# A change to a kernel

A Trainium2 kernel in raw Bass. Each change is traced through the code before it is run; then its result is given, and at the end why.

## The inputs

From the reference program:

~~~python
kernel_name = 'mk_decoder_preln_d2_seqx_r8_2d64e8'
~~~

The reference program's inputs, by name, type and shape:

~~~text
x: float32 [32, 64, 128]
ctx_512: float32 [32, 64, 64]
itok_BxS2xS_0_7: int32 [32, 64, 64]
L0_attn_wq: float32 [128, 128]
L0_attn_bq: float32 [128]
L0_attn_wk: float32 [128, 128]
L0_attn_bk: float32 [128]
L0_attn_wv: float32 [128, 128]
L0_attn_bv: float32 [128]
L0_attn_wo: float32 [128, 128]
L0_attn_bo: float32 [128]
L0_xattn_Wq: float32 [128, 1024]
L0_xattn_Wk: float32 [64, 1024]
L0_xattn_Wv: float32 [64, 1024]
L0_xattn_Wo: float32 [1024, 128]
L0_xattn_bo: float32 [128]
L0_ffn_W1: float32 [128, 32]
L0_ffn_b1: float32 [32]
L0_ffn_W2: float32 [32, 8]
L0_ffn_b2: float32 [8]
L0_ffn_Wa: float32 [8, 128, 512]
L0_ffn_Wb: float32 [8, 512, 128]
L1_attn_Wq: float32 [128, 128]
L1_attn_Wk: float32 [128, 128]
L1_attn_Wv: float32 [128, 128]
L1_attn_Wo: float32 [128, 128]
L1_attn_norm_w: float32 [16]
L1_xattn_proj_in: float32 [8, 256, 128]
L1_xattn_proj_out: float32 [8, 128, 256]
L1_ffn_Wr: float32 [128, 16]
L1_ffn_br: float32 [16]
L1_ffn_W1: float32 [16, 128, 512]
L1_ffn_W3: float32 [16, 128, 512]
L1_ffn_W2: float32 [16, 512, 128]
L1_ffn_gamma: float32 [16, 128]
L1_ffn_beta: float32 [16, 128]
~~~

## The kernel

This version passes the check below. Parts that the changes do not touch are left out, as marked.

~~~python
from contextlib import ExitStack
import numpy as np
import concourse.bass as bass
from concourse import mybir
from concourse.alu_op_type import AluOpType as ALU
ACT = mybir.ActivationFunctionType
AX = mybir.AxisListType
F32 = mybir.dt.float32
I32 = mybir.dt.int32
U32 = mybir.dt.uint32
B, S, D = 32, 64, 128
P = 128
T = B * S // P
EPS = 1e-5
H0, DH0 = 16, 8
HX, DX = 16, 64
CD = 64
JX = HX * CD // P
E0, F0, K0, R0 = 8, 512, 3, 32
H1, D1 = 8, 16
# ... lines 21 to 27 stand in the diff
        self.sem, self.base, self.per, self.unit, self.credit = sem, base, per, unit, credit
        self.item, self.k = None, 0
    def did(self, instruction, n):
        self.item, self.k = n, self.k + 1 if n == self.item else 1
# ... lines 32 to 37 stand in the diff
        return self, n, (self.per if k is None else k)
class Line(Signal):
    def __init__(self, sem, unit=1):
        super().__init__(sem, 0, 1, unit)
        self.count = 0
    def did(self, instruction):
        self.count += 1
        return super().did(instruction, Item(self.count - 1))
    def all(self):
        return self.at(Item(self.count - 1))
class Alternating:
    def __init__(self, even, odd):
        self.pair = even, odd
    def did(self, instruction, n):
        return self.pair[n.c % 2].did(instruction, n.half())
    def at(self, n):
        return self.pair[n.c % 2].at(n.half())
class Signals:
    def __init__(self, nc, ctx):
        self.nc, self.ctx, self.made, self.used = nc, ctx, {}, {}
    def new(self, count, per=1, unit=1, credit=0, queue="own"):
        kept = self.made.setdefault((unit, queue), [])
        k = self.used.setdefault((unit, queue), 0)
        if k == len(kept):
            kept.append([self.ctx.enter_context(self.nc.semaphore(f"{queue}_{unit}_{k}")), 0])
        self.used[(unit, queue)] = k + 1
        if credit:
            self.nc.vector.sem_inc(kept[k][0], credit * per * unit)
        base = kept[k][1] + credit * per * unit
        kept[k][1] = base + count * per * unit
        return Signal(kept[k][0], base, per, unit, credit)
    def alternating(self, count, per=1, queue="own"):
        return Alternating(self.new(-(-count // 2), per, 16, queue=queue), self.new(count // 2, per, 16, queue=queue))
    def recycle(self):
        self.used = {}
class Item:
    def __init__(self, c, i=None, scale=0):
        self.c, self.i, self.scale = c, i, scale
# ... lines 76 to 87 left out
    def times(self, a, b=0):
        return self.c * a + b if self.i is None else self.i * (self.scale * a) + (self.c * a + b)
def after(engine, *marks):
    latest = {}
    for signal, n, k in filter(None, marks):
        reached = n.c * signal.per + k
        if signal not in latest or reached > latest[signal][0]:
            latest[signal] = reached, n
    for signal, (reached, n) in latest.items():
        u = signal.unit
        engine.wait_ge(signal.sem, n.times(signal.per * u, (reached - n.c * signal.per) * u + signal.base))
def pipeline(nc, count, steps, lead=0):
    depth = max(lag for lag, _ in steps)
    def at(m, parity, low=0, high=None):
        for lag, step in steps:
            if high is None or low <= m.c - lag < high:
                step(m - lag, (parity - lag) % 2)
    start = depth + 2
    passes = max(0, count - start) // 2
    for m in range(start):
        at(Item(m), m % 2, 0, count)
    if passes:
        with nc.Fori(0, passes) as i:
            for u in range(2):
                at(Item(start + u, i, 2), (start + u) % 2)
    for m in range(start + 2 * passes, count + depth):
        at(Item(m), m % 2, 0, count)
# ... lines 115 to 122 stand in the diff
            return ctx.enter_context(nc.semaphore(name))
        def sb(name, shape, dt=F32, at=None):
            return (at or ctx).enter_context(nc.sbuf_tensor(name, shape, dt))
        def twice(name, shape, dt=F32, at=None):
            return [sb(f"{name}{u}", shape, dt, at) for u in range(2)]
        PE, DVE, ACTE, POOL, SP = nc.tensor, nc.vector, nc.scalar, nc.gpsimd, nc.sync
        v = nc.vector
        signals = Signals(nc, ctx)
        new = signals.new
        bank = [ctx.enter_context(nc.psum_tensor(f"bank{k}", [P, 512], F32)) for k in range(8)]
        pe_line, dve_line, act_line, pool_line, sp_line = (Line(sem(f"{n}_line")) for n in ("pe", "dve", "act", "pool", "sp"))
        spare = sem("spare")
        def apart(engine, *marks):
            after(engine, *marks)
            engine.sem_inc(spare)
        def stage_end(keep=False):
            ends = [line.did(engine.drain()) for engine, line in
                    ((PE, pe_line), (DVE, dve_line), (ACTE, act_line), (POOL, pool_line))]
            for engine in (PE, DVE, ACTE, POOL, SP):
                after(engine, *ends)
            if not keep:
                signals.recycle()
        def chain(*instructions):
            for make in instructions:
                done = dve_line.did(make())
                after(DVE, done)
            return done
        def fill(dst, value):
            after(POOL, pool_line.all() if pool_line.count else None)
            return pool_line.did(nc.gpsimd.memset(dst, value))
        def loads(name):
            return Line(sem(name), 16)
        def load(line, dst, src, queue=SP):
            return line.did(queue.dma_start(dst, src))
        def row(src, parts=P):
            return src.rearrange("(o n) -> o n", o=1).to_broadcast([parts, src.shape[0]])
        X = sb("X", [P, T, D])
# ... lines 160 to 166 stand in the diff
        o_tok, oT = twice("o_tok", [P, D]), twice("oT", [P, P])
# ... lines 168 to 174 stand in the diff
        assert 2 * E0 * F0 == E1 * F1
        w2e = narrow_mem[:].rearrange("p (e d) -> p e d", d=D)
        w13 = sb("w13", [P, E1, 2 * F1])
        wpi, wpo = sb("wpi", [P, EX, FX]), sb("wpo", [P, EX, FX // P, D])
        rw1, rw2, rb1, rb2 = sb("rw1", [P, R0]), sb("rw2", [R0, E0]), sb("rb1", [R0, 1]), sb("rb2", [B, E0])
        wqk1, wv1, wo1, nw1 = sb("wqk1", [P, 2, D]), sb("wv1", [P, D]), sb("wo1", [P, D]), sb("nw1", [P, 1])
        wr, br = sb("wr", [P, E1]), sb("br", [P, E1])
# ... lines 182 to 196 stand in the diff
            def moments(self, n, u, *ready):
                apart(DVE, *ready, self.normed.at(n - 2), self.stats.at(n - 2))
                self.stats.did(v.bn_stats(self.stat[u][:], X[:, n.times(1), :]), n)
# ... lines 200 to 202 left out
            def invert(self, n, u):
                after(DVE, self.stats.at(n, 2), self.root.at(n - 2))
                done = self.stats.did(v.tensor_scalar(self.ve[u][:], self.mv[u][:, 1:2], EPS, None, ALU.add), n)
                after(POOL, done, self.normed.at(n - 2))
                self.root.did(nc.gpsimd.tensor_tensor(self.rstd[u][:], self.ve[u][:], neghalf[:, 0:1], ALU.pow), n)
            def begin(self, n, u, *ready):
# ... lines 209 to 227 stand in the diff
        load(first_ld, wq0[:], a["L0_attn_wq"])
        load(first_ld, wkv0[:, 0:D], a["L0_attn_wk"])
        load(first_ld, wkv0[:, D:2 * D], a["L0_attn_wv"])
# ... lines 231 to 249 left out
        zeroed = fill(wvT[:], 0.0)
# ... lines 251 to 278 left out
        for engine in (PE, DVE, ACTE, POOL):
            after(engine, pool_line.all(), first_ld.all())
        norm = Norm(bank[0][:, 0:P], pool_step=lambda n, u, x, h: nc.gpsimd.tensor_tensor(x, x, bo0[:], ALU.add))
        made, q_read, biased, k_read, q_mapped, k_mapped = new(T, 2), new(T, 2), new(T), new(T, 2), new(T), new(T)
        sums_made, sums_masked, applied, divided = new(T, 2), new(T, 2), new(T), new(T, 3)
        o_turned, o_moved, projected, streamed = new(T), new(T), new(T), new(T)
# ... lines 285 to 359 left out
        if stages >= 2:
# ... lines 361 to 377 left out
            ZONE_LAG = 5
# ... lines 379 to 454 left out
            pipeline(nc, T, [(0, keys_load), (2, values_load), (3, cross_turn),
                             (1, lambda n, u: norm.finish(n, u, queried.at(n - 2))), (ZONE_LAG, zone_norm.finish),
                             (0, norm.moments), (4, lambda n, u: zone_norm.moments(n, u, streamed.at(n))),
                             (0, norm.gather), (4, zone_norm.gather), (0, norm.invert), (4, zone_norm.invert),
                             (2, cross_score), (2, cross_share), (3, cross_mix), (1, cross_query), (ZONE_LAG, zone_sum),
                             (3, cross_out)])
# ... lines 461 to 467 stand in the diff
            widened = new(total, chunks)
            by_act = new(total, chunks if gelu else chunks // 2, credit=back)
            by_dve = None if gelu else new(total, chunks // 2, credit=back)
            narrowed, streamed = new(total), new(total, G, credit=2)
            def widen(g, e, n):
                tokens = HT[:, bass.ds(g * G, G), :]
                for c in range(chunks):
# ... lines 475 to 478 left out
                    dst = hid[e % 2][:, c, :]
# ... lines 480 to 485 left out
            def narrow(g, e, n):
                after(PE, by_act.at(n), None if gelu else by_dve.at(n), streamed.at(n - 2))
                o = outs[e % 2]
                for j in range(G):
                    for c in range(chunks):
                        m = nc.tensor.matmul(o[:, j * P:(j + 1) * P], hid[e % 2][:, c, j * P:(j + 1) * P], w_down[:, e, c, :],
                                             start=(c == 0), stop=(c == chunks - 1))
                after(DVE, narrowed.did(m, n), streamed.at(n - 1))
                for j in range(G):
# ... lines 495 to 508 stand in the diff
        weight = sb("weight", [P, T, CD], at=w5)
        picked = sb("picked", [P, G, S], at=w5)
        gate = sb("gate", [P, T, EX], at=w5)
        load(g_ld, chosen[:], a["itok_tokens"].rearrange("(t p) k -> p t k", p=P))
        load(g_ld, weight[:], a["ctx_tokens"].rearrange("(t p) k -> p t k", p=P))
        if stages >= 3:
            w3 = ExitStack()
            sent, routes_ld = loads("routes_sent"), loads("routes_loaded")
            rh, prob, one = sb("rh", [R0, B], at=w3), sb("prob", [B, E0], at=w3), sb("one", [B, 1], at=w3)
            best, best_atf = sb("best", [B, 8], at=w3), sb("best_atf", [B, 8], at=w3)
            best_at = sb("best_at", [B, 8], U32, at=w3)
# ... lines 520 to 525 stand in the diff
            m = act_line.did(nc.scalar.activation(rh[:], bank[6][0:R0, 0:B], ACT.Tanh, bias=rb1[:, 0:1], scale=1.0 / S))
            after(PE, m)
            m = pe_line.did(nc.tensor.matmul(bank[7][0:B, 0:E0], rh[:], rw2[:], start=True, stop=True))
# ... lines 529 to 544 left out
            for k in range(K0):
                dst = zone_b if k == 0 else picked0
# ... lines 547 to 550 left out
            after(SP, m)
            load(sent, a["routes_w"], zone_b[:])
            after(SP, sent.all())
# ... lines 554 to 559 stand in the diff
            after(DVE, routes_ld.all())
            assert E0 == EX
            gates = new(T // G * E0, 2, credit=1)
            def make_gate(g, e, n):
                tiles = bass.ds(g * G, G)
# ... lines 565 to 571 left out
        if stages >= 4:
# ... lines 573 to 585 left out
            PER_BANK = 3
            norm = Norm(bank[0][:, 0:P], sharing=lambda n: ens_norm.moved.at(n - ENS_LAG))
            ens_norm = Norm(bank[0][:, P:2 * P], keep=HT, buffers=1, sharing=lambda n: norm.moved.at((n + (ENS_LAG - 1)).upto(T - 1)))
            ENS_LAG = 8
# ... lines 590 to 671 left out
            stage_end()
            w4.close()
# ... lines 674 to 893 stand in the diff
            if 3 <= stages < 5:
                w3.close()
# ... lines 896 to 899 left out
            after(SP, out_st.all())
def constants():
# ... lines 902 to 908 stand in the diff
    a["consts"] = constants()
    a["ctxT"] = np.ascontiguousarray(a["ctx_512"].transpose(0, 2, 1))
# ... lines 911 to 930 left out
~~~

## The check

Each version is built for the chip and then run in the instruction-level simulator with its race detector on. The run must end, and the outputs must be finite and agree with the reference within bounds. A version can fail by a data race, a semaphore race, a deadlock, NaN or inf, wrong values, a read of memory that it has not written, or a refusal by the build. The simulator fills memory that was never written with NaN and refuses most reads of bytes that still belong to an earlier tile. The race detector takes semaphore waits and drains, with what follows from them, as order. Queue order serves between TensorE's matmuls and transposes, except in the row-tile case below; on another engine it does not order a compute instruction's write after an earlier compute instruction's read, whatever the distance. It also counts as data races, when nothing orders them, two engines on one PSUM bank and 32-partition quadrant, reads included; two matmuls from different row tiles of one tiling mode into one bank and quadrant; and two Pool instructions in which different Q7 cores both read or both write the same 16 partitions, the cores being counted from each operand's start partition. A wait on an engine's compute instruction covers its earlier compute instructions. Most reads of SBUF or PSUM bytes last written under another tensor's name are refused, padding included.

## Change 1, to the kernel above

~~~diff
--- before.py
+++ after.py
@@ -21,7 +21,10 @@
 EX, FX = 8, 256
 E1, F1, K1 = 16, 512, 2
 SLOTS = (K1 * B * S + E1 * (P - 1)) // P + 1
-CONST_WIDTHS = [P, P + H0, H1, P, P, E1, SLOTS]
+CAP = T * P
+SPARE_ROW = E1 * CAP
+IDLE = K1 * B * S
+CONST_WIDTHS = [P, P + H0, H1, P, P, E1, SLOTS, E1, K1 * T, 1]
 G = 4
 class Signal:
     def __init__(self, sem, base, per=1, unit=1, credit=0):
@@ -32,6 +35,9 @@
         assert self.k <= self.per
         instruction.then_inc(self.sem, self.unit)
         return self.at(n, self.k)
+    def did_after(self, engine, n, *marks):
+        after(engine, *marks)
+        engine.sem_inc(self.sem, self.unit)
     def at(self, n, k=None):
         if n < -self.credit:
             return None
@@ -115,8 +121,8 @@
 def build(nc, a, out, stages=6):
     a = dict(a)
     a["routes_w"] = nc.dram_tensor("routes_w", (B, E0), F32, kind="Internal").ap()
-    for n in ("routed_rows", "expert_rows"):
-        a[n] = nc.dram_tensor(n, (SLOTS * P, D), F32, kind="Internal").ap()
+    a["routed_rows"] = nc.dram_tensor("routed_rows", (SPARE_ROW + P, D + 1), F32, kind="Internal").ap()
+    a["answers"] = nc.dram_tensor("answers", (IDLE + SLOTS * P, D), F32, kind="Internal").ap()
     ctx = ExitStack()
     with ctx:
         def sem(name):
@@ -160,7 +166,7 @@
         HT = sb("HT", [P, T, P])
         consts = sb("consts", [P, a["consts"].shape[1]])
         at = iter(np.cumsum([0] + CONST_WIDTHS).tolist())
-        ident, same_head0, head_of1, causal, before, ids, slot_start = (
+        ident, same_head0, head_of1, causal, before, ids, slot_start, first_rows, places_of, idle_place = (
             consts[:, c:c + w] for c, w in zip(at, CONST_WIDTHS))
         neghalf = sb("neghalf", [P, H1])
         hT = twice("hT", [P, P])
@@ -168,7 +174,6 @@
         norm_sets = [tuple(twice(f"{name}_{k}_", [P, w]) for name, w in (("h", D), ("stat", 6), ("mv", 2), ("ve", 1), ("rstd", 1)))
                      for k in range(2)]
         pooled = sb("pooled", [P, B])
-        lg = sb("lg", [P, T, E1])
         narrow_mem = sb("narrow_mem", [P, 2 * E0 * F0])
         wza = narrow_mem[:, 0:E0 * F0].rearrange("p (e f) -> p e f", e=E0)
         wzb = narrow_mem[:, E0 * F0:].rearrange("p (e c d) -> p e c d", e=E0, d=D)
@@ -182,15 +187,18 @@
         r_ld, a_ld, t_ld = loads("router_loaded"), loads("causal_weights_loaded"), loads("router1_loaded")
         first_ld, zones_ld, ens_ld = loads("first_loaded"), loads("zone_weights_loaded"), loads("ensemble_weights_loaded")
         experts_ld, narrow_ld = loads("expert_weights_loaded"), loads("expert_second_weights_loaded")
-        out_st = loads("stored")
+        out_st, padded = loads("stored"), loads("rows_padded")
         x_view = a["x"].rearrange("b s d -> (b s) d").rearrange("(t p) d -> p t d", p=P)
         load(first_ld, X[:], x_view)
         load(first_ld, consts[:], a["consts"])
         neghalf_set = fill(neghalf[:], -0.5)
         class Norm:
-            def __init__(self, turn_bank, keep=None, pool_step=None, count=T, buffers=0, sharing=None, credit=0):
-                self.turn, self.keep, self.pool_step, self.sharing = turn_bank, keep, pool_step, sharing or (lambda n: None)
-                self.h, self.stat, self.mv, self.ve, self.rstd = norm_sets[buffers]
+            def __init__(self, turn_bank, keep=None, pool_step=None, count=T, buffers=0, sharing=None, credit=0,
+                         h_of=None, hT_of=None):
+                self.turn, self.pool_step, self.sharing = turn_bank, pool_step, sharing or (lambda n: None)
+                self.hT_of = hT_of or (lambda n, u: hT[u][:] if keep is None else keep[:, n.times(1), :])
+                self.h_of = h_of or (lambda n, u: norm_sets[buffers][0][u][:])
+                _, self.stat, self.mv, self.ve, self.rstd = norm_sets[buffers]
                 self.stats, self.root, self.normed = new(count, 3, credit=credit), new(count, credit=credit), new(count, credit=credit)
                 self.turned, self.moved = new(count, credit=credit), new(count, credit=credit)
                 self.added = new(count, credit=credit) if pool_step else None
@@ -209,19 +217,18 @@
                 self.moments(n, u, *ready)
                 self.gather(n, u)
                 self.invert(n, u)
-            def finish(self, n, u, *read):
-                after(DVE, self.root.at(n), self.stats.at(n), self.turned.at(n - 2), self.added.at(n - 2) if self.added else None)
-                x, h = X[:, n.times(1), :], self.h[u]
-                normed = self.normed.did(v.tensor_scalar(h[:], x, self.mv[u][:, 0:1], self.rstd[u][:, 0:1],
+            def finish(self, n, u, *read, free=None):
+                after(DVE, free, self.root.at(n), self.stats.at(n), self.turned.at(n - 2), self.added.at(n - 2) if self.added else None)
+                x, h = X[:, n.times(1), :], self.h_of(n, u)
+                normed = self.normed.did(v.tensor_scalar(h, x, self.mv[u][:, 0:1], self.rstd[u][:, 0:1],
                                                          ALU.subtract, ALU.mult), n)
                 if self.added:
                     after(POOL, normed)
-                    self.added.did(self.pool_step(n, u, x, h[:]), n)
+                    self.added.did(self.pool_step(n, u, x, h), n)
                 after(PE, normed, self.moved.at(n - 1), self.sharing(n))
-                turned = self.turned.did(nc.tensor.transpose(self.turn, h[:], ident), n)
+                turned = self.turned.did(nc.tensor.transpose(self.turn, h, ident), n)
                 after(ACTE, turned, *read)
-                dst = hT[u][:] if self.keep is None else self.keep[:, n.times(1), :]
-                self.moved.did(nc.scalar.activation(dst, self.turn, ACT.Copy), n)
+                self.moved.did(nc.scalar.activation(self.hT_of(n, u), self.turn, ACT.Copy), n)
         w1 = ExitStack()
         wq0, wkv0, wo0 = sb("wq0", [P, D], at=w1), sb("wkv0", [P, 2 * D], at=w1), sb("wo0", [P, D], at=w1)
         bq0, bkv0, bo0 = sb("bq0", [P, 1], at=w1), sb("bkv0", [P, 2 * D], at=w1), sb("bo0", [P, D], at=w1)
@@ -461,7 +468,7 @@
             stage_end()
             w2.close()
         w1.close()
-        def experts(count, chunks, w_up, w_down, hid, gate, gelu, beside=None):
+        def experts(count, chunks, w_up, w_down, hid, gate, gelu, beside=None, behind=None):
             ups, outs = bank[0:4], bank[4:6]
             back = len(ups) // chunks
             total = T // G * count
@@ -495,14 +502,41 @@
                     x = X[:, g * G + j, :]
                     streamed.did(v.scalar_tensor_tensor(out=x, in0=o[:, j * P:(j + 1) * P], scalar=gate[:, g * G + j, e:e + 1],
                                                         in1=x, op0=ALU.mult, op1=ALU.add), n)
-            with nc.Fori(0, T // G) as g:
+            def group(g, item):
                 for e in range(count + 1):
                     if e < count:
-                        widen(g, e, Item(e, g, count))
+                        widen(g, e, item(e))
                     if e > 0:
-                        narrow(g, e - 1, Item(e - 1, g, count))
-                    if beside and e < count:
-                        beside(g, e, Item(e, g, count))
+                        narrow(g, e - 1, item(e - 1))
+                    if e < count:
+                        yield e
+            if behind is None:
+                with nc.Fori(0, T // G) as g:
+                    for e in group(g, lambda e: Item(e, g, count)):
+                        if beside:
+                            beside(g, e, Item(e, g, count))
+                return
+            for e in group(0, Item):
+                pass
+            with nc.Fori(0, T // G - 1) as i:
+                for e in group(i + 1, lambda e: Item(e + count, i, count)):
+                    behind(e, Item(0, i, 1), streamed.at(Item(count - 1, i, count)))
+            for e in range(count):
+                behind(e, Item(T // G - 1), streamed.at(Item(total - 1)))
+        rows = sb("rows", [P, G, K1, D + 1])
+        lg, eqs, both = sb("lg", [P, G, E1]), sb("eqs", [P, G, E1]), sb("both", [P, G, E1])
+        hots = [sb(f"hot{k}", [P, G, E1]) for k in range(K1)]
+        tops, rk = sb("tops", [P, K1, G]), sb("rk", [P, K1, G])
+        row_at = sb("row_at", [P, K1, G], U32)
+        place = sb("place", [P, G, E1])
+        shares = sb("shares", [P, K1, T])
+        next_row = sb("next_row", [P, E1])
+        rid, ones = sb("rid", [P, E1]), sb("ones", [P, P])
+        pad_row, hT4 = sb("pad_row", [P, D + 1]), sb("hT4", [P, G, P])
+        size, end, gap, size_i = sb("size", [1, E1]), sb("end", [1, E1]), sb("gap", [1, E1]), sb("size_i", [1, E1], I32)
+        past, past_gap = sb("past", [1, SLOTS, E1]), sb("past_gap", [1, SLOTS, E1])
+        slot_ef, slot_rf = sb("slot_ef", [1, SLOTS]), sb("slot_rf", [1, SLOTS])
+        slot_e, slot_row = sb("slot_e", [1, SLOTS], U32), sb("slot_row", [1, SLOTS], U32)
         w5 = ExitStack()
         g_ld = loads("gates_loaded")
         chosen = sb("chosen", [P, T, S], I32, at=w5)
@@ -520,6 +554,9 @@
             zone_b, picked0 = sb("zone_b", [B, E0], at=w3), sb("picked0", [B, E0], at=w3)
             zone_w = sb("zone_w", [P, T, E0], at=w3)
             ghid = twice("ghid", [P, F0 // P, G * P], at=w3)
+            zeroed = fill(pad_row[:], 0.0)
+            after(DVE, zeroed)
+            pad_made = chain(lambda: v.tensor_copy(pad_row[:, D:], idle_place))
             after(PE, r_ld.all())
             m = pe_line.did(nc.tensor.matmul(bank[6][0:R0, 0:B], rw1[:], pooled[:], start=True, stop=True))
             after(ACTE, m, r_ld.all())
@@ -554,6 +591,9 @@
             for g in range(2):
                 load(routes_ld, zone_w[g * S:(g + 1) * S, :, :],
                      a["routes_w"].rearrange("(o t g) k -> g o t k", o=1, g=2)[g].to_broadcast([S, T, E0]))
+            after(SP, pad_made)
+            load(padded, a["routed_rows"].rearrange("(j p) d -> p j d", p=P),
+                 pad_row[:].unsqueeze(1).to_broadcast([P, SPARE_ROW // P + 1, D + 1]))
         if stages >= 3:
             after(DVE, g_ld.all())
             after(PE, zones_ld.all())
@@ -674,220 +714,268 @@
         if stages >= 5:
             after(PE, ens_ld.all())
             nc.scalar.preload_act_table(ACT.Relu)
-            experts(EX, FX // P, wpi, wpo, [t[:, 0:FX // P, :] for t in ghid], gate, None)
+            GROUPS = T // G
+            norm = Norm(bank[7][:, 0:P], credit=2, h_of=lambda n, u: rows[:, n.c % G, 0, 0:D],
+                        hT_of=lambda n, u: hT4[:, n.c % G, :])
+            rows_sent = new(GROUPS, K1 * G, 16, queue="rows")
+            rows_free = new(GROUPS, credit=1)
+            scored, raised, ranked = new(GROUPS, credit=1), new(GROUPS, credit=1), new(GROUPS, credit=1)
+            copied = new(GROUPS, G, credit=1)
+            after(DVE, t_ld.all(), pool_line.all())
+            chain(lambda: v.tensor_scalar(rid[:], ids, -1.0, float(E1), ALU.mult, ALU.add),
+                  lambda: v.memset(ones[:], 1.0),
+                  lambda: v.tensor_copy(next_row[:], first_rows))
+            for engine in (PE, ACTE):
+                after(engine, t_ld.all(), dve_line.all())
+            over_t = lambda m: m.unsqueeze(2).to_broadcast([P, G, E1])
+            over_e = lambda m: m.unsqueeze(1).to_broadcast([P, G, E1])
+            logits = bank[6][:, 0:G * E1].rearrange("p (t e) -> p t e", t=G)
+            ranks = bank[6][:, G * E1:2 * G * E1].rearrange("p (t e) -> p t e", t=G)
+            totals = bank[6][:, 2 * G * E1:(2 * G + 1) * E1]
+            flat = lambda m: m.rearrange("p t e -> p (t e)")
+            def tiles_of(g):
+                return bass.ds(g.times(G), G)
+            def routing(g):
+                logit = [
+                    lambda: v.tensor_tensor(lg[:], logits, over_e(br[:]), ALU.add),
+                    lambda: v.tensor_reduce(rk[:, 0, :], lg[:], AX.X, ALU.max),
+                    lambda: v.tensor_tensor(lg[:], lg[:], over_t(rk[:, 0, :]), ALU.subtract)]
+                softmax = [
+                    lambda: v.tensor_reduce(rk[:, 0, :], lg[:], AX.X, ALU.add),
+                    lambda: v.reciprocal(rk[:, 0, :], rk[:, 0, :]),
+                    lambda: v.tensor_tensor(lg[:], lg[:], over_t(rk[:, 0, :]), ALU.mult)]
+                choices = []
+                for k in range(K1):
+                    choices += [
+                        lambda k=k: v.tensor_reduce(tops[:, k, :], lg[:], AX.X, ALU.max),
+                        lambda k=k: v.tensor_tensor(eqs[:], lg[:], over_t(tops[:, k, :]), ALU.is_equal),
+                        lambda: v.tensor_tensor(eqs[:], eqs[:], over_e(rid[:]), ALU.mult),
+                        lambda k=k: v.tensor_reduce(rk[:, k, :], eqs[:], AX.X, ALU.max),
+                        lambda k=k: v.tensor_tensor(hots[k][:], over_e(rid[:]), over_t(rk[:, k, :]), ALU.is_equal)]
+                    if k == 0:
+                        choices += [lambda: v.scalar_tensor_tensor(out=lg[:], in0=hots[0][:], scalar=-2.0, in1=lg[:],
+                                                                   op0=ALU.mult, op1=ALU.add)]
+                choices += [lambda: v.tensor_tensor(both[:], hots[0][:], hots[1][:], ALU.add)]
+                share = [
+                    lambda: v.tensor_tensor(rk[:, 0, :], tops[:, 0, :], tops[:, 1, :], ALU.add),
+                    lambda: v.reciprocal(rk[:, 0, :], rk[:, 0, :]),
+                    lambda: v.tensor_tensor(shares[:, :, tiles_of(g)], tops[:], rk[:, 0:1, :].to_broadcast([P, K1, G]), ALU.mult),
+                    lambda: v.tensor_copy(rows[:, :, :, D], places_of.rearrange("p (t k) -> p t k", k=K1)[:, tiles_of(g), :])]
+                placing = [
+                    lambda: v.tensor_tensor(place[:], ranks, over_e(next_row[:]), ALU.add),
+                    lambda: v.tensor_tensor(next_row[:], next_row[:], totals, ALU.add)]
+                for k in range(K1):
+                    placing += [
+                        lambda k=k: v.tensor_tensor(hots[k][:], hots[k][:], place[:], ALU.mult),
+                        lambda k=k: v.tensor_reduce(rk[:, k, :], hots[k][:], AX.X, ALU.add)]
+                placing += [lambda: v.tensor_copy(row_at[:], rk[:])]
+                return logit, softmax, choices, share, placing
+            parts = routing(Item(0))
+            routed = new(GROUPS, sum(map(len, parts)), credit=1)
+            reached = [sum(map(len, parts[:k + 1])) for k in range(len(parts))]
+            LOGIT, SOFTMAX, CHOICES, SHARE, PLACING = range(5)
+            def route(g, part, *marks):
+                marks += (routed.at(g, reached[part - 1]) if part else routed.at(g - 1)),
+                for make in routing(g)[part]:
+                    after(DVE, *marks)
+                    marks = (routed.did(make(), g),)
+            def tile(g, t):
+                return Item(g.c * G + t, g.i, g.scale * G)
+            def norm_begin(g, t, ready=None):
+                norm.begin(tile(g, t), t % 2, ready)
+            def norm_finish(g, t):
+                n = tile(g, t)
+                norm.finish(n, t % 2, scored.at(g - 1), free=rows_free.at(g - 1))
+            def second_row(g, t):
+                after(ACTE, norm.normed.at(tile(g, t)), rows_free.at(g - 1))
+                copied.did(nc.scalar.activation(rows[:, t, 1, 0:D], rows[:, t, 0, 0:D], ACT.Copy), g)
+            def score(g, t):
+                after(PE, norm.moved.at(tile(g, t)), routed.at(g - 1))
+                m = nc.tensor.matmul(bank[6][:, t * E1:(t + 1) * E1], hT4[:, t, :], wr[:], start=True, stop=True)
+                if t == G - 1:
+                    scored.did(m, g)
+            def rank(g):
+                after(PE, routed.at(g, reached[CHOICES]))
+                nc.tensor.matmul(flat(ranks), before, flat(both[:]), start=True, stop=False)
+                for d in range(1, G):
+                    nc.tensor.matmul(flat(ranks[:, d:, :]), ones[:], flat(both[:, 0:G - d, :]), start=False, stop=(d == G - 1))
+                for t in range(G):
+                    m = nc.tensor.matmul(totals, ones[:], both[:, t, :], start=(t == 0), stop=(t == G - 1))
+                ranked.did(m, g)
+            def send(g, t):
+                for k in range(K1):
+                    rows_sent.did(nc.gpsimd.indirect_dma_start(
+                        a["routed_rows"], bass.IndirectOffsetOnAxis(ap=row_at[:, k, t:t + 1], axis=0), rows[:, t, k, :], None), g)
+            def behind(e, g, ready):
+                if e == 0:
+                    for t in (0, 1):
+                        norm_begin(g, t, ready)
+                elif e == 1:
+                    for t in (0, 1):
+                        norm_finish(g, t)
+                    for t in (2, 3):
+                        norm_begin(g, t, ready)
+                elif e == 2:
+                    for t in (2, 3):
+                        norm_finish(g, t)
+                    for t in range(G):
+                        second_row(g, t)
+                elif e == 3:
+                    for t in range(G):
+                        score(g, t)
+                    route(g, LOGIT, scored.at(g))
+                    after(ACTE, routed.at(g, reached[LOGIT]))
+                    raised.did(nc.scalar.activation(lg[:], lg[:], ACT.Exp), g)
+                elif e == 4:
+                    route(g, SOFTMAX, raised.at(g))
+                    route(g, CHOICES)
+                elif e == 5:
+                    rank(g)
+                    route(g, SHARE, rows_free.at(g - 1))
+                    route(g, PLACING, ranked.at(g))
+                elif e == 6:
+                    apart(POOL, routed.at(g), copied.at(g), norm.normed.at(tile(g, G - 1)))
+                    for t in range(G):
+                        send(g, t)
+                elif e == 7:
+                    rows_free.did_after(POOL, g, rows_sent.at(g))
+            assert G == 4 and EX == 8
+            after(POOL, padded.all())
+            experts(EX, FX // P, wpi, wpo, [t[:, 0:FX // P, :] for t in ghid], gate, None, behind=behind)
+            for engine in (POOL, SP):
+                after(engine, rows_sent.at(Item(GROUPS - 1)))
+            w6 = ExitStack()
+            shift = P.bit_length() - 1
+            over_slots = lambda m: m.unsqueeze(1).to_broadcast([1, SLOTS, E1])
+            after(DVE, routed.at(Item(GROUPS - 1)))
+            chain(
+                lambda: v.tensor_tensor(size[:], next_row[0:1, :], first_rows[0:1, :], ALU.subtract),
+                lambda: v.tensor_scalar(size[:], size[:], float(P - 1), None, ALU.add),
+                lambda: v.tensor_copy(size_i[:], size[:]),
+                lambda: v.tensor_scalar(size_i[:], size_i[:], shift, shift, ALU.logical_shift_right, ALU.logical_shift_left),
+                lambda: v.tensor_copy(size[:], size_i[:]),
+                lambda: v.tensor_tensor_scan(end[:], ones[0:1, 0:E1], size[:], 0.0, ALU.mult, ALU.add),
+                lambda: v.tensor_scalar(gap[:], size[:], -1.0, float(CAP), ALU.mult, ALU.add),
+                lambda: v.tensor_tensor(past[:], over_slots(end[:]), slot_start[0:1, :].unsqueeze(2).to_broadcast([1, SLOTS, E1]),
+                                        ALU.is_le),
+                lambda: v.tensor_reduce(slot_ef[:], past[:], AX.X, ALU.add),
+                lambda: v.tensor_scalar(slot_e[:], slot_ef[:], float(E1 - 1), None, ALU.min),
+                lambda: v.tensor_tensor(past_gap[:], past[:], over_slots(gap[:]), ALU.mult),
+                lambda: v.tensor_reduce(slot_rf[:], past_gap[:], AX.X, ALU.add),
+                lambda: v.tensor_tensor(slot_rf[:], slot_rf[:], slot_start[0:1, :], ALU.add),
+                lambda: v.tensor_scalar(slot_row[:], slot_rf[:], float(SPARE_ROW), None, ALU.min))
             stage_end()
             w3.close()
             w5.close()
         if stages >= 6:
-            w6 = ExitStack()
-            zero = sb("zero", [P, D], at=w6)
-            sent_rows = signals.alternating(T + 2, K1, "rows")
-            eqs = sb("eqs", [P, T, E1], at=w6)
-            first, second = sb("first", [P, T, E1], at=w6), sb("second", [P, T, E1], at=w6)
-            m1, m2, rk = sb("m1", [P, T], at=w6), sb("m2", [P, T], at=w6), sb("rk", [P, T], at=w6)
-            rid = sb("rid", [P, E1], at=w6)
-            Hn = HT
-            after(POOL, fill(zero[:], 0.0))
-            rows_p = a["routed_rows"].rearrange("(j p) d -> p j d", p=P)
-            for u in range(2):
-                for k in range(K1):
-                    part = slice((2 * u + k) * SLOTS // 4, (2 * u + k + 1) * SLOTS // 4)
-                    zeroed = sent_rows.did(nc.gpsimd.dma_start(rows_p[:, part, :], zero[:].unsqueeze(1).to_broadcast([P, SLOTS // 4, D])),
-                                           Item(u))
-            norm = Norm(bank[7][:, 0:P], pool_step=lambda n, u, x, h: nc.gpsimd.tensor_copy(Hn[:, n.times(1), :], h))
-            scored, kept = new(T), new(T)
-            after(PE, t_ld.all())
-            def score(n, u):
-                after(PE, norm.moved.at(n), kept.at(n - 1))
-                m = scored.did(nc.tensor.matmul(bank[6][:, 0:E1], hT[u][:], wr[:], start=True, stop=True), n)
-                after(ACTE, m)
-                kept.did(nc.scalar.activation(lg[:, n.times(1), :], bank[6][:, 0:E1], ACT.Copy), n)
-            pipeline(nc, T, [(0, norm.begin), (1, lambda n, u: norm.finish(n, u, scored.at(n - 2))), (1, score)])
-            for engine in (POOL, SP):
-                after(engine, sent_rows.at(Item(0)), sent_rows.at(Item(1)))
-            stage_end(keep=True)
-            after(DVE, t_ld.all())
-            over_t = lambda m: m[:].unsqueeze(2).to_broadcast([P, T, E1])
-            over_e = lambda m: m[:].unsqueeze(1).to_broadcast([P, T, E1])
-            step = chain(
-                lambda: v.tensor_scalar(rid[:], ids, -1.0, float(E1), ALU.mult, ALU.add),
-                lambda: v.tensor_tensor(lg[:], lg[:], over_e(br), ALU.add),
-                lambda: v.tensor_reduce(m1[:], lg[:], AX.X, ALU.max),
-                lambda: v.tensor_tensor(lg[:], lg[:], over_t(m1), ALU.subtract))
-            after(ACTE, step)
-            after(DVE, act_line.did(nc.scalar.activation(lg[:], lg[:], ACT.Exp)))
-            chain(
-                lambda: v.tensor_reduce(m1[:], lg[:], AX.X, ALU.add),
-                lambda: v.reciprocal(m1[:], m1[:]),
-                lambda: v.tensor_tensor(lg[:], lg[:], over_t(m1), ALU.mult))
-            for most, hot in ((m1, first), (m2, second)):
-                chain(
-                    lambda: v.tensor_reduce(most[:], lg[:], AX.X, ALU.max),
-                    lambda: v.tensor_tensor(eqs[:], lg[:], over_t(most), ALU.is_equal),
-                    lambda: v.tensor_tensor(eqs[:], eqs[:], over_e(rid), ALU.mult),
-                    lambda: v.tensor_reduce(rk[:], eqs[:], AX.X, ALU.max),
-                    lambda: v.tensor_tensor(hot[:], over_e(rid), over_t(rk), ALU.is_equal),
-                    lambda: v.scalar_tensor_tensor(out=lg[:], in0=hot[:], scalar=-2.0, in1=lg[:], op0=ALU.mult, op1=ALU.add))
-            ones = sb("ones", [P, P], at=w6)
-            both = eqs
-            step = chain(
-                lambda: v.tensor_tensor(rk[:], m1[:], m2[:], ALU.add),
-                lambda: v.reciprocal(rk[:], rk[:]),
-                lambda: v.tensor_tensor(m1[:], m1[:], rk[:], ALU.mult),
-                lambda: v.tensor_tensor(m2[:], m2[:], rk[:], ALU.mult),
-                lambda: v.memset(ones[:], 1.0),
-                lambda: v.tensor_tensor(both[:], first[:], second[:], ALU.add))
-            flat = both[:].rearrange("p t e -> p (t e)")
-            after(PE, step)
-            nc.tensor.matmul(bank[0][:, 0:T * E1], before, flat, start=True, stop=True)
-            counted = pe_line.did(nc.tensor.matmul(bank[1][:, 0:T * E1], ones[:], flat, start=True, stop=True))
-            after(DVE, counted)
-            sums = [sb(f"sums{k}", [P, T, E1], at=w6) for k in range(2)]
-            place = sb("place", [P, T, E1], at=w6)
-            size, end, begin = sb("size", [P, E1], at=w6), sb("end", [P, E1], at=w6), sb("begin", [P, E1], at=w6)
-            size_i = sb("size_i", [P, E1], I32, at=w6)
-            totals = bank[1][:, 0:T * E1].rearrange("p (t e) -> p t e", t=T)
-            chain(lambda: v.tensor_copy(sums[0][:], totals))
-            k, reach = 0, 1
-            while reach < T:
-                chain(lambda: v.tensor_copy(sums[1 - k][:, 0:reach, :], sums[k][:, 0:reach, :]),
-                      lambda: v.tensor_tensor(sums[1 - k][:, reach:, :], sums[k][:, reach:, :], sums[k][:, 0:T - reach, :], ALU.add))
-                k, reach = 1 - k, reach * 2
-            run_sum = sums[k]
-            where = sb("where", [P, T, K1], U32, at=w6)
-            shift = P.bit_length() - 1
-            chain(
-                lambda: v.tensor_scalar(size[:], run_sum[:, T - 1, :], float(P - 1), None, ALU.add),
-                lambda: v.tensor_copy(size_i[:], size[:]),
-                lambda: v.tensor_scalar(size_i[:], size_i[:], shift, shift, ALU.logical_shift_right, ALU.logical_shift_left),
-                lambda: v.tensor_copy(size[:], size_i[:]),
-                lambda: v.tensor_tensor_scan(end[:], ones[:, 0:E1], size[:], 0.0, ALU.mult, ALU.add),
-                lambda: v.tensor_tensor(begin[:], end[:], size[:], ALU.subtract),
-                lambda: v.tensor_tensor(place[:], run_sum[:], totals, ALU.subtract),
-                lambda: v.tensor_tensor(place[:], place[:], bank[0][:, 0:T * E1].rearrange("p (t e) -> p t e", t=T), ALU.add),
-                lambda: v.tensor_tensor(place[:], place[:], over_e(begin), ALU.add))
-            for k, hot in enumerate((first, second)):
-                chain(
-                    lambda: v.tensor_tensor(hot[:], hot[:], place[:], ALU.mult),
-                    lambda: v.tensor_reduce(rk[:], hot[:], AX.X, ALU.add),
-                    lambda: v.tensor_copy(where[:, :, k], rk[:]))
-            past = sb("past", [1, SLOTS, E1], at=w6)
-            slot_ef = sb("slot_ef", [1, SLOTS], at=w6)
-            slot_e = sb("slot_e", [1, SLOTS], U32, at=w6)
-            chain(
-                lambda: v.tensor_tensor(past[:], end[0:1, :].unsqueeze(1).to_broadcast([1, SLOTS, E1]),
-                                        slot_start[0:1, :].unsqueeze(2).to_broadcast([1, SLOTS, E1]), ALU.is_le),
-                lambda: v.tensor_reduce(slot_ef[:], past[:], AX.X, ALU.add),
-                lambda: v.tensor_scalar(slot_e[:], slot_ef[:], float(E1 - 1), None, ALU.min))
-            stage_end(keep=True)
-            row_at = twice("row_at", [P, K1], U32, at=w6)
-            sent_row = twice("sent_row", [P, D], at=w6)
-            placed, copied = new(T), new(T)
-            def dispatch(n, u):
-                for engine in (DVE, ACTE):
-                    after(engine, sent_rows.at(n))
-                m1_ = placed.did(v.tensor_copy(row_at[u][:], where[:, n.times(1), :]), n)
-                m2_ = copied.did(nc.scalar.activation(sent_row[u][:], Hn[:, n.times(1), :], ACT.Copy), n)
-                apart(POOL, m1_, m2_)
-                for k in range(K1):
-                    sent_rows.did(nc.gpsimd.indirect_dma_start(
-                        a["routed_rows"], bass.IndirectOffsetOnAxis(ap=row_at[u][:, k:k + 1], axis=0), sent_row[u][:], None), n + 2)
-            pipeline(nc, T, [(0, dispatch)])
-            for engine in (POOL, SP):
-                after(engine, sent_rows.at(Item(T)), sent_rows.at(Item(T + 1)))
-            stage_end()
             _, stat, mv, ve, rstd = norm_sets[0]
-            xg, yn = twice("xg", [P, D], at=w6), twice("yn", [P, D], at=w6)
+            xg, yn = twice("xg", [P, D + 1], at=w6), twice("yn", [P, D], at=w6)
+            places, answer_at = sb("places", [P, SLOTS], at=w6), twice("answer_at", [P, 1], U32, at=w6)
+            aside = twice("aside", [P, 1], at=w6)
             gb = twice("gb", [P, 2 * D], at=w6)
             silu = twice("silu", [P, F1], at=w6)
             prodT = twice("prodT", [P, F1 // P, P], at=w6)
-            rows_in, affine_in, y_out = (signals.alternating(SLOTS, queue="slots") for _ in range(3))
-            x_turned, x_moved = new(SLOTS), new(SLOTS)
+            rows_in, affine_in = (signals.alternating(SLOTS, queue="slots") for _ in range(2))
+            answered = signals.alternating(SLOTS, queue="answers")
+            x_turned, x_moved, noted, addressed = new(SLOTS), new(SLOTS), new(SLOTS, 2), new(SLOTS)
             widened, gated, product = new(SLOTS, 2), new(SLOTS), new(SLOTS)
             p_turned, p_moved, narrowed = new(SLOTS), new(SLOTS), new(SLOTS)
-            measured, rooted, normed, scaled = new(SLOTS, 3), new(SLOTS), new(SLOTS), new(SLOTS, 2)
+            moments, rooted, normed, scaled = new(SLOTS, 3), new(SLOTS), new(SLOTS), new(SLOTS, 2)
             after(PE, experts_ld.all(), narrow_ld.all())
-            def expert_of(engine, n):
-                return engine.value_load(slot_e[0:1, bass.ds(n.times(1), 1)], min_val=0, max_val=E1 - 1)
+            narrow_expert = {}
+            def number_of(engine, table, n, last):
+                return engine.value_load(table[0:1, bass.ds(n.times(1), 1)], min_val=0, max_val=last)
             def slot_load(n, u):
-                after(SP, x_turned.at(n - 2))
-                rows_in.did(SP.dma_start(xg[u][:], a["routed_rows"][bass.ds(n.times(P), P), :]), n)
+                first = number_of(SP, slot_row, n, SPARE_ROW)
+                apart(SP, x_turned.at(n - 2))
+                apart(SP, noted.at(n - 2))
+                rows_in.did(SP.dma_start(xg[u][:], a["routed_rows"][bass.ds(first, P), :]), n)
             def slot_affine(n, u):
-                e = expert_of(SP, n)
+                e = number_of(SP, slot_e, n, E1 - 1)
                 after(SP, scaled.at(n - 2))
                 affine_in.did(SP.dma_start(gb[u][:], a["gamma_beta"][bass.ds(e, 1), :].to_broadcast([P, 2 * D])), n)
             def slot_turn(n, u):
                 after(PE, rows_in.at(n), x_moved.at(n - 1))
-                m = x_turned.did(nc.tensor.transpose(bank[7][:, 0:P], xg[u][:], ident), n)
+                m = x_turned.did(nc.tensor.transpose(bank[7][:, 0:P], xg[u][:, 0:D], ident), n)
                 after(ACTE, m, widened.at(n - 2))
                 x_moved.did(nc.scalar.activation(hT[u][:], bank[7][:, 0:P], ACT.Copy), n)
+            def slot_note(n, u):
+                now = bass.ds(n.times(1), 1)
+                after(DVE, rows_in.at(n), noted.at(n - 2))
+                m = noted.did(v.scalar_tensor_tensor(out=aside[u][:], in0=xg[u][:, D:], scalar=float(IDLE), in1=slot_start[:, now],
+                                                     op0=ALU.is_ge, op1=ALU.mult), n)
+                after(DVE, m)
+                noted.did(v.tensor_tensor(places[:, now], aside[u][:], xg[u][:, D:], ALU.add), n)
+            def slot_address(n, u):
+                after(DVE, noted.at(n), answered.at(n - 2))
+                addressed.did(v.tensor_copy(answer_at[u][:], places[:, bass.ds(n.times(1), 1)]), n)
             def slot_widen(n, u):
-                e = expert_of(PE, n)
+                e = number_of(PE, slot_e, n, E1 - 1)
                 after(PE, x_moved.at(n), gated.at(n - 2), product.at(n - 2))
-                up1, up3 = bank[2 * u], bank[2 * u + 1]
-                m1_ = widened.did(nc.tensor.matmul(up1[:], hT[u][:], w13[:, e, 0:F1], start=True, stop=True), n)
-                m3_ = widened.did(nc.tensor.matmul(up3[:], hT[u][:], w13[:, e, F1:2 * F1], start=True, stop=True), n)
-                after(ACTE, m1_, p_turned.at(n - 2))
-                m = gated.did(nc.scalar.activation(silu[u][:], up1[:], ACT.Silu), n)
-                after(DVE, m, m3_)
-                product.did(v.tensor_tensor(silu[u][:], silu[u][:], up3[:], ALU.mult), n)
+                gate_up, value_up = bank[2 * u], bank[2 * u + 1]
+                g = widened.did(nc.tensor.matmul(gate_up[:], hT[u][:], w13[:, e, 0:F1], start=True, stop=True), n)
+                w = widened.did(nc.tensor.matmul(value_up[:], hT[u][:], w13[:, e, F1:2 * F1], start=True, stop=True), n)
+                after(ACTE, g, p_turned.at(n - 2))
+                m = gated.did(nc.scalar.activation(silu[u][:], gate_up[:], ACT.Silu), n)
+                after(DVE, m, w)
+                product.did(v.tensor_tensor(silu[u][:], silu[u][:], value_up[:], ALU.mult), n)
             def slot_turn_hidden(n, u):
                 after(PE, product.at(n), p_moved.at(n - 1))
                 for c in range(F1 // P):
                     m = nc.tensor.transpose(bank[4][:, c * P:(c + 1) * P], silu[u][:, c * P:(c + 1) * P], ident)
                 after(ACTE, p_turned.did(m, n), narrowed.at(n - 2))
                 p_moved.did(nc.scalar.activation(prodT[u][:], bank[4][:].rearrange("p (c n) -> p c n", c=F1 // P), ACT.Copy), n)
+            def slot_narrow_expert(n, u):
+                narrow_expert[0] = number_of(PE, slot_e, n, E1 - 1)
             def slot_narrow(n, u):
-                e = expert_of(PE, n)
+                e = narrow_expert[0]
                 after(PE, p_moved.at(n), normed.at(n - 2))
                 y = bank[5 + u][:, 0:D]
                 for c in range(F1 // P):
                     m = nc.tensor.matmul(y, prodT[u][:, c, :], w2e[:, e * (F1 // P) + c, :], start=(c == 0), stop=(c == F1 // P - 1))
-                after(DVE, narrowed.did(m, n))
-                apart(DVE, measured.did(v.bn_stats(stat[u][:], y), n))
-                after(DVE, measured.did(v.bn_aggr(mv[u][:], stat[u][:]), n))
-                m = measured.did(v.tensor_scalar(ve[u][:], mv[u][:, 1:2], EPS, None, ALU.add), n)
+                narrowed.did(m, n)
+            def slot_moments(n, u):
+                y = bank[5 + u][:, 0:D]
+                apart(DVE, narrowed.at(n))
+                apart(DVE, moments.did(v.bn_stats(stat[u][:], y), n))
+                after(DVE, moments.did(v.bn_aggr(mv[u][:], stat[u][:]), n))
+                m = moments.did(v.tensor_scalar(ve[u][:], mv[u][:, 1:2], EPS, None, ALU.add), n)
                 after(POOL, m)
                 rooted.did(nc.gpsimd.tensor_tensor(rstd[u][:], ve[u][:], neghalf[:, 0:1], ALU.pow), n)
             def slot_finish(n, u):
-                after(DVE, rooted.at(n), y_out.at(n - 2))
+                after(DVE, rooted.at(n), answered.at(n - 2))
                 m = normed.did(v.tensor_scalar(yn[u][:], bank[5 + u][:, 0:D], mv[u][:, 0:1], rstd[u][:, 0:1],
                                                ALU.subtract, ALU.mult), n)
                 after(POOL, m, affine_in.at(n))
                 after(POOL, scaled.did(nc.gpsimd.tensor_tensor(yn[u][:], yn[u][:], gb[u][:, 0:D], ALU.mult), n))
-                scaled.did(nc.gpsimd.tensor_tensor(yn[u][:], yn[u][:], gb[u][:, D:2 * D], ALU.add), n)
-            def slot_store(n, u):
-                after(SP, scaled.at(n))
-                y_out.did(SP.dma_start(a["expert_rows"][bass.ds(n.times(P), P), :], yn[u][:]), n)
+                m = scaled.did(nc.gpsimd.tensor_tensor(yn[u][:], yn[u][:], gb[u][:, D:2 * D], ALU.add), n)
+                apart(POOL, m, addressed.at(n))
+                answered.did(nc.gpsimd.indirect_dma_start(
+                    a["answers"], bass.IndirectOffsetOnAxis(ap=answer_at[u][:, 0:1], axis=0), yn[u][:], None), n)
             nc.scalar.preload_act_table(ACT.Silu)
-            pipeline(nc, SLOTS, [(0, slot_load), (5, slot_store), (3, slot_affine), (3, slot_turn_hidden), (1, slot_turn),
-                                 (4, slot_finish), (2, slot_widen), (3, slot_narrow)])
-            for engine in (POOL, SP):
-                after(engine, y_out.at(Item(SLOTS - 2)), y_out.at(Item(SLOTS - 1)))
+            pipeline(nc, SLOTS, [(0, slot_load), (4, slot_affine), (4, slot_narrow_expert), (1, slot_turn), (1, slot_note),
+                                 (4, slot_narrow), (3, slot_turn_hidden), (5, slot_address), (5, slot_finish), (4, slot_moments), (2, slot_widen)])
+            for engine in (ACTE, SP):
+                after(engine, answered.at(Item(SLOTS - 2)), answered.at(Item(SLOTS - 1)))
             stage_end()
-            got = [twice(f"got{k}_", [P, D], at=w6) for k in range(K1)]
-            got_rows = signals.alternating(T, K1, "rows")
-            stored = signals.alternating(T, queue="slots")
-            placed, taken = new(T), new(T, K1)
-            o_view = out.rearrange("b s d -> (b s) d")
-            def fetch(n, u):
-                after(DVE, got_rows.at(n - 2))
-                m = placed.did(v.tensor_copy(row_at[u][:], where[:, n.times(1), :]), n)
-                apart(POOL, m, taken.at(n - 2))
+            got = sb("got", [P, T, K1, D], at=w6)
+            answers_p = a["answers"][0:IDLE, :].rearrange("(t p k) d -> p t (k d)", p=P, k=K1)
+            o_view = out.rearrange("b s d -> (b s) d").rearrange("(t p) d -> p t d", p=P)
+            arrived = [loads(f"answers_loaded{g}") for g in range(T // G)]
+            for g in range(T // G):
+                tiles = slice(g * G, (g + 1) * G)
+                load(arrived[g], got[:, tiles, :, :].rearrange("p t k d -> p t (k d)"), answers_p[:, tiles, :])
+            for g in range(T // G):
+                after(DVE, arrived[g].all())
                 for k in range(K1):
-                    got_rows.did(nc.gpsimd.indirect_dma_start(
-                        got[k][u][:], None, a["expert_rows"], bass.IndirectOffsetOnAxis(ap=row_at[u][:, k:k + 1], axis=0)), n)
-            def combine(n, u):
-                after(DVE, got_rows.at(n))
-                x = X[:, n.times(1), :]
-                for k, w in enumerate((m1, m2)):
-                    m = taken.did(v.scalar_tensor_tensor(out=x, in0=got[k][u][:], scalar=w[:, bass.ds(n.times(1), 1)],
-                                                         in1=x, op0=ALU.mult, op1=ALU.add), n)
+                    for t in range(g * G, (g + 1) * G):
+                        x = X[:, t, :]
+                        m = dve_line.did(v.scalar_tensor_tensor(out=x, in0=got[:, t, k, :], scalar=shares[:, k, t:t + 1],
+                                                                in1=x, op0=ALU.mult, op1=ALU.add))
                     after(DVE, m)
                 after(SP, m)
-                stored.did(SP.dma_start(o_view[bass.ds(n.times(P), P), :], x), n)
-            pipeline(nc, T, [(0, fetch), (1, combine)])
-            after(SP, stored.at(Item(T - 2)), stored.at(Item(T - 1)))
+                load(out_st, o_view[:, g * G:(g + 1) * G, :], X[:, g * G:(g + 1) * G, :])
+            after(SP, out_st.all())
             w6.close()
         if stages < 6:
             if stages < 3: w5.close()
@@ -902,7 +990,8 @@
     r, c = np.arange(P)[:, None], np.arange(P)[None, :]
     masks = [r == c, np.concatenate([r // DH0 == c // DH0, r // DH0 == c[:, :H0]], axis=1), r // D1 == c[:, :H1],
              (r // S == c // S) & (c >= r), r < c,
-             c[:, :E1] + 0 * r, P * c[:, :SLOTS] + 0 * r]
+             c[:, :E1] + 0 * r, P * c[:, :SLOTS] + 0 * r, CAP * c[:, :E1] + 0 * r,
+             K1 * (P * (c[:, :K1 * T] // K1) + r) + c[:, :K1 * T] % K1, IDLE + r]
     return np.concatenate([m.astype(np.float32) for m in masks], axis=1)
 def lay_out(inputs):
     a = {n: np.ascontiguousarray(v) for n, v in inputs.items()}
~~~

### Trace

1. Hunks in order.
- Constants: CAP = 2048, SPARE_ROW = 32768, IDLE = 4096; three more const columns groups (16, 32, 1).
- `did_after`: a wait, then `sem_inc`.
- DRAM: routed_rows is (32896, 129), answers is (4096 + 48·128, 128).
- Norm takes `h_of`, `hT_of` and `free`.
- `experts` gains `behind`; new SBUF tensors `rows`, `lg`, `hots`, `row_at`, `shares` and others.
- pad_row is filled and sent over routed_rows under `padded`.
- Stage 5 now normalizes, routes and sends rows one group behind the experts, in banks 6 and 7.
- Stage 6 loads slots by `slot_row`, scatters into answers, then combines from `got`.
- `constants()` gets three masks.

2. Do the constants line up? Widths E1, K1*T, 1 match `CAP*c`, `K1*(P*(c//K1)+r)+c%K1`, `IDLE+r`, in the order of the unpacking. `places_of` at tile t, partition p, choice k is 2(128t+p)+k, and `answers_p` reads `"(t p k) d -> p t (k d)"`, the same numbering. SLOTS = 6128//128+1 = 48.

3. Is pad_row written before its read? `fill` writes it on Pool, `after(DVE, zeroed)` precedes the copy of column 128, and `after(SP, pad_made)` precedes the DMA. The destination is 257 blocks of 128 rows, 2056 runs per engine at 8 partitions each, below the 65,535 limit that the Trainium skill's DMA page gives. `after(POOL, padded.all())` stands before every send, so pads cannot overwrite rows.

4. The `behind` loop. Group 0 runs with `Item(e)`, c 0..7; the loop i = 0..2 runs group i+1 with `Item(e+8, i, 8)`, so at i = 0 c 8..15, at i = 2 c 24..31. Behind it is g = i, then `Item(3)`. The readiness mark is `Item(7, i, 8)`: the last expert of group i, issued at e = 8 of that group's own pass, before the loop body. The last one is Item(31). All earlier in issue, so no cycle there.

5. Are credits right? For g = Item(0, i, 1), `rows_free.at(g - 1)` has c = -1, credit 1, and evaluates at i = 0 to the base, which the DVE credit alone reaches. Norm tiles are `Item(t, i, 4)`; n-2 = -2 with credit 2. Pool's first `rows_free` increment follows `routed.at(g)`, hence DVE's credit, so no other increment can stand in for it. routed counts 3+3+11+4+7 = 28 per group; `reached` is 3, 6, 17, 21, 28, and each instruction waits for the one before.

6. `rows` reuse. finish(t) writes `rows[:, t, 0, 0:D]`. Last readers in group g-1: the transpose (`turned.at(n - 2)`, in order past n-4), the ACT copy and the send. Sends wait for `copied.at(g)`, and `rows_free.did_after(POOL, g, rows_sent.at(g))` comes after all 8 DMAs (8·16 = 128 per group). `free=rows_free.at(g-1)` closes it. Could eight DMAs on one semaphore let a partial count pass? The wait is for the full count of the group, and the next group's sends are issued only after it. The D column waits on `rows_free.at(g-1)` at SHARE; row_at is written later on the same engine, behind that wait.

7. PSUM bank 6. Score writes columns 0..63 after `routed.at(g-1)`; DVE reads after `scored`. Rank writes 64..143 after CHOICES, when DVE's logits read is over; DVE reads after `ranked`. Does the second start flag break an accumulation? Ranks is begun over all 64 columns, gets d = 1, 2, 3, and is finished before `totals` starts; clearing leaves data. Bank 7 is used only by transposes, each after `moved.at(n-1)`; experts use banks 0..5. No DVE operation takes two PSUM inputs: `ranks` and `totals` are each paired with SBUF.

8. `lg`, `both`, `hT4`: Exp waits for LOGIT's third step, SOFTMAX for `raised`. `both` is rewritten in the next CHOICES, after PLACING waited for `ranked`. `hT4[:, t]` is rewritten after `scored.at(g-1)`, passed as `*read`.

9. Row numbers. place = base CAP·e + earlier totals + rank inside the tile + earlier tiles of the group. d adds `both[:, 0:G-d]` to `ranks[:, d:]`, which gives tile t all tiles below it. An expert receives at most 2048 rows, so regions never overlap. slot_row = 128j + Σ(CAP − size) over finished experts: for expert e, e·CAP + 128j − end(e−1). After all experts it is at least 32768 and the `min` makes it SPARE_ROW, which holds pads. Every start is a multiple of 128, so a pad at partition p carries 4096+p.

10. slot_note: `(xg >= IDLE) * slot_start` adds 128j only to pads, giving distinct answers rows up to 4096+48·128−1, in bounds. All 4096 real rows are written once, so `got` reads nothing unwritten. Zero rows yield variance 0 plus EPS, finite.

11. Slot pipeline. xg[u]: the load waits for `x_turned` and `noted` at n-2. answer_at and yn wait for `answered.at(n-2)`, and the scatter waits for `m` and `addressed.at(n)`. Slot_moments lost its place behind narrow: does mv[u] overwrite a live value? Narrow waits `normed.at(n - 2)`, and moments wait `narrowed.at(n)`, so it follows the reader. ve's reader, the Pool pow, is awaited by finish n-2. rstd is rewritten by Pool after it waited for that `normed`. Issue order: finish n-2 is at tick n+3, narrow n at n+4; hidden turn n at n+3 needs narrowed n-2, from n+2. No cycle. `narrow_expert` is read in the tick that loads it.

12. The end. ACT and SP wait for both parities of `answered`; with stage_end the loads follow. Each `arrived[g]` has its own semaphore; `after(DVE, m)` after each k separates the two updates of X; SP waits before storing.

13. Space. New residents are about 16 KiB; less the old lg it is about 15 KiB. Listed residents and stage 5 buffers come near 180 KiB; w4's buffers are left out, so the stage 4 total cannot be formed. w6 is opened before w3 and w5 close, but nothing is allocated in it until afterwards.

14. Weighing: no fault was found. The riskiest new access is the reuse of `rows` under in-flight scatters, closed by `rows_free.did_after(POOL, g, rows_sent.at(g))`. What remains open is space in unseen stage 4 lines and builder handling of `Item` expressions. The forecast is that it passes.

Verdict before the run: it passes the check (chance of passing: 77 in 100).

### Result

The version passed the check.

## Why change 1 passed

A near version failed with a data race:

~~~text
RaceCondition: Single-core race (core 0)
WRITE(answers) without proper synchronization with prior op WRITE(answers) that updates answers_16_1 to 16, but this WRITE only waited on answers_16_1 >= 0. Both are SDMA packets (numbered per (queue, engine) ring, over the whole run, in the order their producers registered them): prior is packet #33 on SWDGE queue 0 (qPoolDynamic) engine 14; current is packet #34 on SWDGE queue 0 (qPoolDynamic) engine 14: same ring (engine 14), but no packet from #33 up to (not including) #34 carries DMB or WB, and a bit on the later packet itself orders nothing before it. Remedy: DMB or WB on the earlier pac [cut]
[cut]
~~~

From that version to this one (the hunks that bear on the fault; one other is left out):

~~~diff
--- before.py
+++ after.py
@@ -123,5 +123,5 @@
     a["routes_w"] = nc.dram_tensor("routes_w", (B, E0), F32, kind="Internal").ap()
     a["routed_rows"] = nc.dram_tensor("routed_rows", (SPARE_ROW + P, D + 1), F32, kind="Internal").ap()
-    a["answers"] = nc.dram_tensor("answers", (IDLE + P, D), F32, kind="Internal").ap()
+    a["answers"] = nc.dram_tensor("answers", (IDLE + SLOTS * P, D), F32, kind="Internal").ap()
     ctx = ExitStack()
     with ctx:
@@ -872,4 +872,5 @@
             xg, yn = twice("xg", [P, D + 1], at=w6), twice("yn", [P, D], at=w6)
             places, answer_at = sb("places", [P, SLOTS], at=w6), twice("answer_at", [P, 1], U32, at=w6)
+            aside = twice("aside", [P, 1], at=w6)
             gb = twice("gb", [P, 2 * D], at=w6)
             silu = twice("silu", [P, F1], at=w6)
@@ -877,5 +878,5 @@
             rows_in, affine_in = (signals.alternating(SLOTS, queue="slots") for _ in range(2))
             answered = signals.alternating(SLOTS, queue="answers")
-            x_turned, x_moved, noted, addressed = new(SLOTS), new(SLOTS), new(SLOTS), new(SLOTS)
+            x_turned, x_moved, noted, addressed = new(SLOTS), new(SLOTS), new(SLOTS, 2), new(SLOTS)
             widened, gated, product = new(SLOTS, 2), new(SLOTS), new(SLOTS)
             p_turned, p_moved, narrowed = new(SLOTS), new(SLOTS), new(SLOTS)
@@ -899,6 +901,10 @@
                 x_moved.did(nc.scalar.activation(hT[u][:], bank[7][:, 0:P], ACT.Copy), n)
             def slot_note(n, u):
-                after(DVE, rows_in.at(n))
-                noted.did(v.tensor_copy(places[:, bass.ds(n.times(1), 1)], xg[u][:, D:]), n)
+                now = bass.ds(n.times(1), 1)
+                after(DVE, rows_in.at(n), noted.at(n - 2))
+                m = noted.did(v.scalar_tensor_tensor(out=aside[u][:], in0=xg[u][:, D:], scalar=float(IDLE), in1=slot_start[:, now],
+                                                     op0=ALU.is_ge, op1=ALU.mult), n)
+                after(DVE, m)
+                noted.did(v.tensor_tensor(places[:, now], aside[u][:], xg[u][:, D:], ALU.add), n)
             def slot_address(n, u):
                 after(DVE, noted.at(n), answered.at(n - 2))
~~~

The weakest place is the scatter into `answers`. Rows of `routed_rows` that received no token carry 4096 + p, and many of the 48 slots hold such pads.

A scatter waits only through `answered.at(n - 2)`, so the scatters of slots n-1 and n can be in flight together. Both the Trainium skill's DMA page and the message say that the same ring alone does not order two writes; the page gives the kernel author the completion wait as the order, and the message names a DMB or WB bit on the earlier packet.

In the near version `places` was a plain copy of the row's last column, and `answers` had `IDLE + P` rows, so pads on the same partition p in two slots hit one row. The message fits that, though it does not name the rows: it reports a write to `answers` against a prior write that brings `answers_16_1` to 16, where the later one waited only for 0. The odd semaphore's first item is slot 1; the later scatter is likely slot 2's.

Here `op0=ALU.is_ge, op1=ALU.mult` gives 128j for pads and 0 for real rows, and the following add makes the address 4096 + p + 128j. It ends at 10239, inside `IDLE + SLOTS * P` = 10240 rows. Real rows have unique numbers below 4096, so no two scatters share a row and no wait is needed. `got` reads only `[0:IDLE]`; what the pads leave in `answers` is never read.

On a chip. No chip run of this version is shown, and a pass in the simulator leaves that open.

The trace in hindsight. Step 10 decided it: pad addresses offset by slot, real rows written once, all in bounds. It never said that adjacent scatters are unordered, so it gave no reason why distinct pad rows are needed, and step 14 named another access as the riskiest.

One count in step 5 is false: "routed counts 3+3+11+4+7 = 28". CHOICES has 6 + 5 + 1 = 12 instructions, so the count is 29 and `reached` is 3, 6, 18, 22, 29. The ordering conclusion is unaffected.

Step 13 rested on left-out stage 4 buffers and a rough total; the pass settles that space and the builder's handling of `Item` suffice.

To carry over. When scatters with only a two-back wait write padded rows to a dump area, check that pads from neighbouring slots get different rows, since the shared DMA ring does not order their writes.
